# A change to a kernel

A Trainium2 kernel in raw Bass. Each change is traced through the code before it is run; then its result is given, and at the end why.

## The inputs

From the reference program:

~~~python
kernel_name = 'mk_gnn_preln_d2_gnn_r32_2545f6'
~~~

The reference program's inputs, by name, type and shape:

~~~text
x: float32 [3125, 64]
src: int32 [103125]
dst: int32 [103125]
edge_weight: float32 [103125]
node_vec: float32 [3125]
L0_gnn_w11: float32 [64, 64]
L0_gnn_b11: float32 [64]
L0_gnn_w12: float32 [64, 64]
L0_gnn_b12: float32 [64]
L0_gnn_w21: float32 [64, 128]
L0_gnn_b21: float32 [128]
L0_gnn_w22: float32 [128, 64]
L0_gnn_b22: float32 [64]
L0_gnn_w31: float32 [64, 64]
L0_gnn_b31: float32 [64]
L0_gnn_w32: float32 [64, 64]
L0_gnn_b32: float32 [64]
L1_gnn_init_w: float32 [64, 128]
L1_gnn_init_b: float32 [128]
L1_gnn_te_w1: float32 [128, 128]
L1_gnn_te_b1: float32 [128]
L1_gnn_te_w2: float32 [128, 128]
L1_gnn_te_b2: float32 [128]
L1_gnn_gat_w0: float32 [128, 256]
L1_gnn_att_src0: float32 [8, 32]
L1_gnn_att_dst0: float32 [8, 32]
L1_gnn_gat_b0: float32 [256]
L1_gnn_adj_w0: float32 [128, 256]
L1_gnn_adj_b0: float32 [256]
L1_gnn_bn_g0: float32 [256]
L1_gnn_bn_b0: float32 [256]
L1_gnn_gat_w1: float32 [256, 256]
L1_gnn_att_src1: float32 [8, 32]
L1_gnn_att_dst1: float32 [8, 32]
L1_gnn_gat_b1: float32 [256]
L1_gnn_adj_w1: float32 [256, 256]
L1_gnn_adj_b1: float32 [256]
L1_gnn_bn_g1: float32 [256]
L1_gnn_bn_b1: float32 [256]
L1_gnn_gat_w2: float32 [256, 128]
L1_gnn_att_src2: float32 [8, 16]
L1_gnn_att_dst2: float32 [8, 16]
L1_gnn_gat_b2: float32 [128]
L1_gnn_adj_w2: float32 [256, 128]
L1_gnn_adj_b2: float32 [128]
L1_gnn_bn_g2: float32 [128]
L1_gnn_bn_b2: float32 [128]
L1_gnn_out_w: float32 [128, 64]
L1_gnn_out_b: float32 [64]
~~~

## The kernel

This version passes the check below. Parts that the changes do not touch are left out, as marked.

~~~python
from contextlib import ExitStack
import numpy as np
import concourse.bass as bass
from concourse import mybir
F32, I32, BF16 = mybir.dt.float32, mybir.dt.int32, mybir.dt.bfloat16
ALU, ACT, AX = mybir.AluOpType, mybir.ActivationFunctionType, mybir.AxisListType
R_MAX = bass.bass_isa.ReduceOp.max
P = 128
N = 3125
E = 103125
D = 64
LD = 128
HEADS = 8
TILES = -(-N // P)
T = TILES + 1
NP = T * P
LAST = N - (TILES - 1) * P
PAD = NP
BLOCK = 64
EP = -(-E // (P * 2)) * P * 2
EC = EP // P
BLOCKS = EP // BLOCK
SLOTS = 4
PER_BLOCK = BLOCK // SLOTS
DVE_TILES = T // 2
SORT_TILES = EP // P
RING = 6
TILE_AT = SLOTS
CHUNK = TILE_AT + 1
CHUNKS = E // SLOTS + T + PER_BLOCK * T + RING
# ... lines 31 to 34 left out
PAIR = 2
STEPS = T // PAIR
# ... lines 37 to 41 left out
NA = TILES * P
NODE_STRIPS = [(n, min(STRIP, NA - n)) for n in range(0, NA, STRIP)]
# ... lines 44 to 49 left out
PI_MID = float(np.float32(np.round((TWO_PI - PI_HI) * 2.0**20) / 2.0**20))
PI_LO = float(np.float32(TWO_PI - PI_HI - PI_MID))
ROUND = 12582912.0
class Chain:
    def __init__(self, eng, sem):
        self.eng, self.sem, self.n = eng, sem, 0
# ... lines 56 to 65 left out
    def reset(self):
        if self.n:
            self.eng.sem_inc(self.sem, -self.n)
        self.n = 0
def take(eng, sem, n=1):
    eng.wait_ge(sem, n)
    eng.sem_inc(sem, -n)
def program(nc, a, out, debug):
# ... lines 74 to 76 left out
    sw_d = dram("sw_d", (EP + 2 * BLOCK, 2))
    sdst_d = dram("sdst_d", (EP,), I32)
# ... lines 79 to 81 left out
    rec_d = dram("rec_d", (NP, 4))
    ell_d = dram("ell_d", (CHUNKS, P, CHUNK), I32)
    adj_t = dram("adj_t", (NA + BLOCK, NA))
# ... lines 85 to 87 left out
    with ExitStack() as ctx:
        def sb(name, shape, dt=F32):
            return ctx.enter_context(nc.sbuf_tensor(name, shape, dt))
        def sem(name):
            return ctx.enter_context(nc.semaphore(name))
# ... lines 93 to 125 left out
        src_i, w_f = rf[:, 0:EC].bitcast(I32), rf[:, EC:2 * EC]
        sw = rf[:, 2 * EC:4 * EC].rearrange("p (e c) -> p e c", c=2)
        dst_i = rf[:, 4 * EC:4 * EC + T * BLOCK].bitcast(I32).rearrange("p (t k) -> p t k", k=BLOCK)
        dst_f = af[:, 0:T * BLOCK].rearrange("p (t k) -> p t k", k=BLOCK)
        below = af[:, T * BLOCK:2 * T * BLOCK].rearrange("p (t k) -> p t k", k=BLOCK)
        tops_i = af[0:1, 2 * T * BLOCK:2 * T * BLOCK + BLOCKS].bitcast(I32)
        tops_f = xf[0:1, 0:BLOCKS]
        zeros = sb("zeros", [1, 4 * BLOCK])
        id_i, id_f = sb("id_i", [P, T], I32), sb("id_f", [P, T])
        slot_i, slot_f = sb("slot_i", [P, BLOCK], I32), sb("slot_f", [P, BLOCK])
        cnt, blk, rp, rp1 = (sb(n, [P, T]) for n in ("cnt", "blk", "rp", "rp1"))
        blk_i, rank_i = sb("blk_i", [P, T], I32), sb("rank_i", [P, T], I32)
        key, rank = sb("key", [P, T]), sb("rank", [P, T])
        dst_all, falls = xf[:, NP:NP + EC].bitcast(I32), xf[:, NP + EC:NP + 2 * EC]
        dst_next, unsorted = sb("dst_next", [P, 1], I32), sb("unsorted", [P, 1])
        sort_n, sort_i = sb("sort_n", [P, 1]), sb("sort_i", [P, 1], I32)
        later = sb("later", [P, P])
        edge_dst, edge_src = sb("edge_dst", [P, 1], I32), sb("edge_src", [P, 1], I32)
# ... lines 144 to 146 left out
        place_i, count_i, spare_i = (sb(n, [P, 1], I32) for n in ("place_i", "count_i", "spare_i"))
        count_to, next_place = sb("count_to", [P, 1], I32), sb("next_place", [P, 1])
        node_count, node_scan, node_start, node_sum = (sb(n, sh) for n, sh in (
            ("node_count", [P, T]), ("node_scan", [P, T]), ("node_start", [P, T]), ("node_sum", [P, 1])))
        tops_all, junk_a = af[:, 2 * T * BLOCK + BLOCKS:2 * T * BLOCK + 2 * BLOCKS], rf[:, 0:NP]
        tops_junk = rf[:, 4 * EC + T * BLOCK:4 * EC + T * BLOCK + BLOCKS]
        id_half, key_neg = sb("id_half", [P, T]), sb("key_neg", [P, T])
        cnt_a, rank_a = sb("cnt_a", [P, T]), sb("rank_a", [P, T])
        e_end = sb("e_end", [1, 1])
        rec = sb("rec", [P, T, 4])
        vec = sb("vec", [P, T])
        recs = sb("recs", [P, T, 4])
        node_i = sb("node_i", [P, T], I32)
        tmp_i, first_i = sb("tmp_i", [P, T], I32), sb("first_i", [P, T], I32)
        first_blk = sb("first_blk", [P, T + 1])
        blocks_f = sb("blocks_f", [P, T])
        bit, nbit = sb("bit", [P, 6, T]), sb("nbit", [P, 6, T])
        deg_max = sb("deg_max", [P, T])
        chunks_i, blocks_i = sb("chunks_i", [P, T], I32), sb("blocks_i", [P, T], I32)
        chunks_f, start_f, zero_t = (sb(n, [P, T]) for n in ("chunks_f", "start_f", "zero_t"))
        first_blk_at, block_start_i = sb("first_blk_at", [P, T]), sb("block_start_i", [P, T], I32)
        start_i, meta = sb("start_i", [P, T], I32), sb("meta", [P, 2], I32)
        at_blk, next_blk, left, blocks_left, is_last, tile_no = (
            sb(n, [P, 1]) for n in ("at_blk", "next_blk", "left", "blocks_left", "is_last", "tile_no"))
        pick_i = sb("pick_i", [P, 2], I32)
        pair = sb("pair", [P, 2, 2 * BLOCK])
# ... lines 173 to 179 stand in the diff
        ell = [sb(f"ell{u}", [P, CHUNK], I32) for u in range(RING)]
        rows_all = sb("rows_all", [P, max(RING * SLOTS * max(gat_row), 2 * BLOCK * BLOCK)])
        rows = [rows_all[:, u * SLOTS * max(gat_row):(u + 1) * SLOTS * max(gat_row)] for u in range(RING)]
        zero_rows = rows_all[:, 0:NP + 1 + P]
        same_w = rows_all[:, 0:BLOCK * BLOCK].rearrange("p (r q) -> p r q", q=BLOCK)
        adj_buf = [t[:, 0:2 * NA].rearrange("p (b n) -> p b n", n=NA) for t in (xf, rf)]
        h_st = [sb(f"h_st{u}", [P, 2, D]) for u in range(2)]
        agg_sb = rows_all[0:D, 0:NA]
        gin_mid = [rows_all[:, NP + u * STRIP:NP + (u + 1) * STRIP] for u in range(2)]
# ... lines 189 to 192 left out
        tile_kept = sb("tile_kept", [1, RING], I32)
        no_sums = sb("no_sums", [P, max(gat_row)])
        score = sb("score", [P, SLOTS, HEADS])
        lrel, ex_in = sb("lrel", [P, SLOTS + 1, HEADS]), sb("ex_in", [P, SLOTS + 1, HEADS])
        shrink = [sb(f"shrink{u}", [P, HEADS]) for u in range(RING)]
        x_st = [sb(f"x_st{u}", [P, 2 * PAIR * P]) for u in range(2)]
        row_st = [sb(f"row_st{u}", [P, PAIR, max(gat_row) + HEADS]) for u in range(2)]
        row_node = [sb(f"row_node{u}", [P, PAIR], I32) for u in range(2)]
# ... lines 201 to 206 left out
        A_ps = [[banks[:, 4 * u + b, :] for b in range(PAIR)] for u in range(2)]
# ... lines 208 to 219 left out
        order_known = {e: sem(f"order_known_{e}") for e in ("sp", "pool", "pe")}
# ... lines 221 to 232 left out
        pick_ready, pair_gathered = sem("pick_ready"), sem("pair_gathered")
        ell_ready, ell_stored, ell_free_new = sem("ell_ready"), sem("ell_stored"), sem("ell_free_new")
        pads_stored = sem("pads_stored")
        dve_chain, act_done, pool_chain = sem("dve_chain"), sem("act_done"), sem("pool_chain")
        ticks = {e: sem(f"ticks_{e}") for e in ("dve", "pool", "act")}
# ... lines 238 to 245 left out
        means_kept, bn_in, bn_done, silu_in, silu_done = (sem(n) for n in ("means_kept", "bn_in", "bn_done", "silu_in", "silu_done"))
        row_ready = sem("row_ready")
        row_stored = [[sem(f"row_stored{u}_{b}") for b in range(PAIR)] for u in range(2)]
        x_staged = sem("x_staged")
        xT_made = sem("xT_made")
        mid_made = [sem(f"mid_made{u}") for u in range(PAIR)]
        mid_copied = [sem(f"mid_copied{u}") for u in range(PAIR)]
        A_made = sem("A_made")
# ... lines 254 to 260 stand in the diff
        agg_made, agg_copied = sem("agg_made"), [sem(f"agg_copied{u}") for u in range(2)]
        h_ready = sem("h_ready")
        x1_ready, x1_stored = sem("x1_ready"), sem("x1_stored")
        ht_made, ht_copied, x0_made, x0_added = (sem(n) for n in ("ht_made", "ht_copied", "x0_made", "x0_added"))
        sqrt_in, sqrt_done, exp_in, exp_done = (sem(n) for n in ("sqrt_in", "sqrt_done", "exp_in", "exp_done"))
        sin_in, sin_done = sem("sin_in"), sem("sin_done")
        gat_w_ready = sem("gat_w_ready")
        fin_ready, out_stored = sem("fin_ready"), sem("out_stored")
        PREP_STORES = [[len(range((PAIR * u + b) or 2 * PAIR, T, 2 * PAIR)) * 16 for b in range(PAIR)] for u in range(2)]
        LOOP_STORES = [len(range(u, STEPS, 2)) * 16 for u in range(2)]
        SCATTERED = 16
        GROUP = 16 * SLOTS
        block = ctx.enter_context(nc.Block())
        def in_steps(eng, body):
            with eng.Fori(0, STEPS // 2) as it:
                for u in range(2):
                    body(it * 2 + u, u, it)
            body(STEPS - 1, 0, STEPS // 2)
        def plane(ap):
            return ap.rearrange("p a f -> p (a f)")
        @block.sync
        def _(sp):
# ... lines 283 to 285 left out
            def load_tops(dst):
                sp.dma_start(tops_i, dst.rearrange("(a b k) -> a b k", a=1, k=BLOCK)[:, :, 0], allow_slow_non_contiguous=True)\
# ... lines 288 to 295 left out
            sp.dma_start(sw_d[EP:EP + 2 * BLOCK, :].rearrange("(a e) c -> a (e c)", a=1), zeros[:, :]).then_inc(sw_stored, 16)
            sp.dma_start(cnt_d.rearrange("(a n) c -> a (n c)", a=1), zero_rows[0:1, :]).then_inc(count_zeroed, 16)
            take(sp, order_known["sp"])
            sort_tiles = sp.value_load(sort_i[0:1, 0:1], min_val=0, max_val=SORT_TILES)
            def sort_loads():
                with sp.Fori(0, sort_tiles) as it:
                    take(sp, sort_free)
                    at = bass.ds(it * P, P)
# ... lines 304 to 307 left out
            with sp.If(sort_tiles > 0):
# ... lines 309 to 319 left out
                sp.sem_inc(sort_free, 1)
# ... lines 321 to 327 left out
            for l in range(3):
                sp.dma_start(gat_tab[l][PAD:PAD + 1, :], pad_row[l][:, :]).then_inc(pads_stored, 16)
            take(sp, rp_ready)
            sp.dma_start(rp_d[0:NP].rearrange("(p t) -> p t", p=P), rp[:, :]).then_inc(rp_stored, 16)
            sp.dma_start(rp_d[NP:NP + 1].rearrange("(a b) -> a b", a=1), e_end[:, :]).then_inc(rp_stored, 16)
            sp.wait_ge(rp_stored, 32)
            sp.dma_start(rp1[:, :], rp_d[1:NP + 1].rearrange("(p t) -> p t", p=P)).then_inc(rp1_landed, 16)
            take(sp, key_ready)
            sp.dma_start(key_d.rearrange("(p t) -> p t", p=P), key[:, :]).then_inc(key_stored, 16)
            sp.wait_ge(key_stored, 16)
            sp.dma_start(key_all, key_d.partition_broadcast(P)).then_inc(key_landed, 16)
            sp.wait_ge(scattered, 16)
            for u in range(2):
                for b in range(PAIR):
                    sp.wait_ge(row_stored[u][b], PREP_STORES[u][b])
            sp.dma_start(recs[:, :, :], rec_d.rearrange("(t p) c -> p t c", p=P)).then_inc(recs_landed, 16)
            take(sp, meta_sp)
            with sp.Fori(0, T) as t:
                blocks = sp.value_load(blocks_i[0:1, bass.ds(t, 1)], min_val=1, max_val=BLOCKS + 1)
                start = sp.value_load(start_i[0:1, bass.ds(t, 1)], min_val=0, max_val=CHUNKS - PER_BLOCK)
                with sp.Fori(0, blocks) as s:
                    take(sp, ell_ready)
                    row = nc.s_assert_within(start + s * PER_BLOCK, 0, CHUNKS - PER_BLOCK,
                                             skip_runtime_bounds_check_because="CHUNKS has room for every tile's last block")
                    sp.dma_start(ell_d[bass.ds(row, PER_BLOCK), :, :].rearrange("k p c -> p k c"),
                                 ell_new[:, :, :]).then_inc(ell_stored, 16)
                    take(sp, ell_stored, 16)
                    sp.sem_inc(ell_free_new, 1)
            take(sp, adj_built)
            def load_adj(u, at):
                take(sp, adj_free[u])
                sp.dma_start(adj_buf[u], adj_t[bass.ds(at * (2 * P), 2 * P), :].rearrange("(b p) n -> p b n", p=P)).then_inc(adj_landed[u], 16)
            for l in range(3):
                load_adj(l % 2, 0)
                with sp.Fori(0, DOUBLES // 2 - 1) as it:
# ... lines 363 to 366 left out
                sp.dma_start(adj_buf[l % 2][:, 0, :], adj_t[NA - P:NA, :]).then_inc(adj_landed[l % 2], 16)
            take(sp, x1_ready)
            sp.dma_start(x1_d.rearrange("(t p) f -> p t f", p=P), x_res[:, :, :]).then_inc(x1_stored, 16)
            rounds = sp.value_load(meta[0:1, 0:1], min_val=1, max_val=CHUNKS // RING)
            for layer in range(3):
                with sp.Fori(0, rounds) as it:
                    for u in range(RING):
                        take(sp, ell_free)
                        sp.dma_start(ell[u][:, :], ell_d[bass.ds(it * RING + u, 1), :, :].rearrange("k p c -> (k p) c"))\
                          .then_inc(ell_landed[u], 16)
        @block.gpsimd
        def _(pool):
            g = nc.gpsimd
            chain = Chain(pool, pool_chain)
            def gather(dst, table, idx):
                return g.indirect_dma_start(out=dst, out_offset=None, in_=table,
                                            in_offset=bass.IndirectOffsetOnAxis(ap=idx, axis=0))
            def scatter(table, idx, data):
                return g.indirect_dma_start(out=table, out_offset=bass.IndirectOffsetOnAxis(ap=idx, axis=0),
                                            in_=data, in_offset=None)
            def add(table, idx, data):
                return g.indirect_dma_start(out=table, out_offset=bass.IndirectOffsetOnAxis(ap=idx, axis=0),
                                            in_=data, in_offset=None, compute_op=ALU.add)
            g.iota(id_i[:, :], pattern=[[1, T]], base=0, channel_multiplier=T).then_inc(iota_done, 1)
            g.iota(slot_i[:, :], pattern=[[1, BLOCK]], base=0, channel_multiplier=0).then_inc(iota_done, 1)
# ... lines 392 to 401 left out
            sort_tiles = pool.value_load(sort_i[0:1, 0:1], min_val=0, max_val=SORT_TILES)
            def sort_scatters(turns_before, placing):
                with pool.Fori(0, sort_tiles) as it:
# ... lines 405 to 407 left out
                    scatter(cnt_d, count_to[:, 0:1], next_place[:, :]).then_inc(counted, 16)
                    if placing:
                        scatter(sw_d, place_i[:, 0:1], edge_sw[:, :]).then_inc(placed, 16)
                        scatter(sdst_d.rearrange("(e a) -> e a", a=1), place_i[:, 0:1], edge_dst[:, :]).then_inc(placed, 16)
                        pool.wait_ge(placed, (it + 1) * 32)
                    pool.wait_ge(counted, (it + turns_before + 1) * 16)
                    pool.sem_inc(ticks["pool"], 1)
                    pool.sem_inc(sort_free, 1)
            with pool.If(sort_tiles > 0):
                sort_scatters(0, False)
                sort_scatters(sort_tiles, True)
            pool.wait_ge(dst_copied, 16)
            take(pool, blk_ready)
            for t in range(T):
                gather(dst_i[:, t, :], sdst_d.rearrange("(b k) -> b k", k=BLOCK), blk_i[:, t:t + 1]).then_inc(dst_gathered, 16)
            take(pool, rec_ready)
            for t in range(T):
                scatter(rec_d, rank_i[:, t:t + 1], rec[:, t, :]).then_inc(row_stored[t // PAIR % 2][t % PAIR] if t else scattered, 16)
            take(pool, deg_ready)
            g.partition_all_reduce(deg_max[:, :], recs[:, :, 1], P, R_MAX).then_inc(deg_maxed, 1)
            take(pool, meta_pool)
            pool.wait_ge(sw_stored, 32)
            sw_blocks = sw_d.rearrange("(b k) c -> b (k c)", k=BLOCK)
            adj_cells = adj_t.rearrange("s (n a) -> (s n) a", a=1)
            def pick_blocks():
# ... lines 433 to 459 stand in the diff
            rounds = pool.value_load(meta[0:1, 0:1], min_val=1, max_val=CHUNKS // RING)
            pool.wait_ge(pads_stored, 3 * 16)
            def chunk_gathers(layer, table, width):
                with pool.Fori(0, rounds) as it:
                    for u in range(RING):
                        take(pool, ell_landed[u], 16)
                        pool.sem_inc(tile_known, 1)
                        take(pool, rows_free)
                        for r in range(SLOTS):
                            gather(rows[u][:, r * width:(r + 1) * width], table, ell[u][:, r:r + 1])\
                                .then_inc(rows_landed[u], 16)
            def store_rows(table, width):
                def store(step, u, turn):
                    for b in range(PAIR):
                        take(pool, row_ready)
                        scatter(table, row_node[u][:, b:b + 1], row_st[u][:, b, 0:width]).then_inc(row_stored[u][b], 16)
                in_steps(pool, store)
            def rows_all_stored(loops):
                for u in range(2):
                    for b in range(PAIR):
                        pool.wait_ge(row_stored[u][b], PREP_STORES[u][b] + LOOP_STORES[u] * loops)
# ... lines 481 to 487 left out
            for t in range(TILES):
                take(pool, fin_ready)
                n = P if t < TILES - 1 else LAST
                scatter(out, node_i[0:n, t:t + 1], x_res[0:n, t, :]).then_inc(out_stored, 16)
            pool.wait_ge(out_stored, 16 * TILES)
        @block.scalar
        def _(act):
# ... lines 495 to 497 left out
            def zero_adj(fills):
                for n in fills:
                    high = min((n + 1) * P, NA + BLOCK)
                    act.dma_start(adj_t[n * P:high, :], zero_rows[0:high - n * P, 0:NA]).then_inc(adj_zeroed, 16)
# ... lines 502 to 504 left out
            s.activation(tops_all, tops_ps[:, 0:BLOCKS], ACT.Copy).then_inc(tops_copied, 1)
# ... lines 506 to 508 left out
            act.sem_inc(tops_counted, 1)
# ... lines 510 to 514 left out
            act.sem_inc(keys_counted, 1)
# ... lines 516 to 550 left out
            for l in range(3):
                m = GIN_MID[l]
                take(act, h_ready)
                def stage_h(u, at):
                    take(act, h_free[u])
                    s.activation(h_st[u][:, :, :], h_in[:, bass.ds(at * 2, 2), :], ACT.Copy).then_inc(h_staged[u], 1)
                stage_h(l % 2, 0)
                with act.Fori(0, DOUBLES // 2 - 1) as it:
# ... lines 559 to 566 left out
                for u in range(2):
                    take(act, h_free[u])
                    act.sem_inc(h_free[u], 1)
                act.sem_inc(adj_free[l % 2], 1)
                act.sem_inc(agg_made, 1)
# ... lines 572 to 592 left out
            for l in range(3):
                width, c = gat_row[l], head[l]
                def keep_rows(step, u, turn):
                    take(act, A_made)
                    for b in range(PAIR):
                        act.wait_ge(row_stored[u][b], turn * 16 + (LOOP_STORES[u] * l + PREP_STORES[u][b]))
                        act.sem_inc(ticks["act"], 1)
                        s.activation(row_st[u][:, b, 0:width + HEADS], A_ps[u][b][:, 0:width + HEADS], ACT.Copy).then_inc(row_made, 1)
                        s.activation(row_node[u][:, b:b + 1], recs[:, bass.ds(step * PAIR + b, 1), 2], ACT.Copy).then_inc(row_ready, 1)
# ... lines 602 to 609 left out
                with act.Fori(0, rounds) as it:
                    for u in range(RING):
                        take(act, exp_in)
                        s.activation(shrink[u][:, :], ex_in[:, SLOTS, :], ACT.Exp)
                        s.activation(rows[u][:, 0:SLOTS * width].rearrange("p (r h q) -> p r h q", h=HEADS, q=c + 1)[:, :, :, c],
                                     ex_in[:, 0:SLOTS, :], ACT.Exp).then_inc(exp_done, 1)
# ... lines 616 to 640 left out
        def _(pe):
# ... lines 642 to 666 left out
            for l in range(3):
# ... lines 668 to 705 left out
                for u in range(2):
                    take(pe, B_free[u])
                    pe.sem_inc(B_free[u], 1)
                if l == 2:
# ... lines 710 to 720 left out
                    for u in range(2):
                        take(pe, B_free[u])
                        pe.sem_inc(B_free[u], 1)
# ... lines 724 to 737 left out
            for l in range(3):
# ... lines 739 to 760 left out
                with pe.Fori(0, rounds) as it:
                    for u in range(RING):
# ... lines 763 to 768 left out
                        pe.sem_inc(sum_made, 1)
                        pe.sem_inc(rows_free, 1)
# ... lines 771 to 786 left out
        def _(dve):
            v = nc.vector
            link = Chain(dve, dve_chain)
            def signal(sm, n=1):
                dve.sem_inc(sm, n)
# ... lines 792 to 803 left out
            v.memset(zero_t[:, :], 0.0)
            v.memset(e_end[:, :], float(E))
# ... lines 806 to 810 left out
            link(v.tensor_reduce(unsorted[:, :], falls[:, 0:EC - 1], AX.X, ALU.max))
# ... lines 812 to 816 left out
            v.tensor_copy(slot_f[:, :], slot_i[:, :])
# ... lines 818 to 825 left out
            link(v.tensor_scalar(sort_n[:, :], unsorted[:, :], float(SORT_TILES), None, ALU.mult))
# ... lines 827 to 830 left out
            sort_tiles = dve.value_load(sort_i[0:1, 0:1], min_val=0, max_val=SORT_TILES)
            link.reset()
            def sort_places(turns_before):
                with dve.Fori(0, sort_tiles) as it:
# ... lines 835 to 837 left out
                    link(v.tensor_scalar(edge_key[:, :], edge_key[:, :], float(NP), None, ALU.min))
                    v.tensor_copy(key_wide[:, :], edge_key[:, 0:1].to_broadcast([P, P]))
# ... lines 840 to 843 left out
                    link(v.tensor_scalar(key_same[:, :], twin_ps, edge_key[:, 0:1], None, ALU.is_equal))
                    link(v.tensor_reduce(twins[:, :], key_same[:, :], AX.X, ALU.add))
                    link(v.tensor_tensor(key_same[:, :], key_same[:, :], later[:, :], ALU.mult))
                    link(v.tensor_reduce(later_twins[:, :], key_same[:, :], AX.X, ALU.add))
                    v.tensor_scalar(spare[:, :], later_twins[:, :], 0.0, None, ALU.is_gt)
                    link(v.tensor_tensor(next_place[:, :], spare_f[:, :], edge_key[:, :], ALU.subtract))
# ... lines 850 to 852 left out
                    signal(ticks["dve"])
                    link(v.tensor_tensor(next_place[:, :], place[:, :], twins[:, :], ALU.add))
                    link(v.tensor_tensor(place[:, :], next_place[:, :], later_twins[:, :], ALU.subtract))
# ... lines 856 to 858 left out
                    link.reset()
            with dve.If(sort_tiles > 0):
                sort_places(0)
                take(dve, counts_landed, 16)
                link(v.tensor_tensor_scan(node_scan[:, :], zero_t[:, :], node_count[:, :], 0.0, ALU.add, ALU.add))
                link(v.tensor_copy(node_sum[:, :], node_scan[:, T - 1:T]))
                signal(key_ready_to_spread)
                link(v.tensor_tensor(node_scan[:, :], node_scan[:, :], node_count[:, :], ALU.subtract))
# ... lines 867 to 869 left out
                link.reset()
# ... lines 871 to 873 left out
                link.reset()
# ... lines 875 to 886 left out
            v.tensor_scalar(dump[:, :], slot_f[:, :], float(NA), None, ALU.add)
            link(v.tensor_tensor(before[:, :, :], slot_f[:, :].unsqueeze(1).to_broadcast([P, BLOCK, BLOCK]),
                                 slot_f[:, :].unsqueeze(2).to_broadcast([P, BLOCK, BLOCK]), ALU.is_lt))
            dve.wait_ge(tops_copied, 1)
            for t in range(DVE_TILES):
                link(v.tensor_scalar(junk[:, 0:BLOCKS], tops_all, id_f[:, t:t + 1], None, ALU.is_lt, ALU.add,
                                     accum_out=cnt[:, t:t + 1]))
            take(dve, tops_counted)
            link(v.tensor_scalar(cnt[:, DVE_TILES:], cnt_a[:, DVE_TILES:], float(BLOCKS), 0.5, ALU.add, ALU.mult))
# ... lines 896 to 900 left out
            link(v.tensor_tensor(below, dst_f, id_f[:, :].unsqueeze(2).to_broadcast([P, T, BLOCK]), ALU.is_lt))
            link(v.tensor_reduce(cnt[:, :], below, AX.X, ALU.add))
            link(v.scalar_tensor_tensor(rp[:, :], blk[:, :], float(BLOCK), cnt[:, :], ALU.mult, ALU.add))
            signal(rp_ready)
            dve.wait_ge(rp1_landed, 16)
            v.tensor_copy(rec[:, :, 0], rp[:, :])
            v.tensor_copy(rec[:, :, 2], id_f[:, :])
            link(v.tensor_tensor(rec[:, :, 1], rp1[:, :], rp[:, :], ALU.subtract))
            link(v.tensor_scalar(key[:, :], rec[:, :, 1], 4095.0, 4096.0, ALU.min, ALU.mult))
            link(v.tensor_tensor(key[:, :], key[:, :], id_f[:, :], ALU.subtract))
# ... lines 911 to 917 left out
            link(v.tensor_scalar(rank[:, DVE_TILES:], rank_a[:, DVE_TILES:], float(NP - 1), 0.5, ALU.add, ALU.mult))
            dve.wait_ge(vec_landed, 16)
            v.tensor_copy(rec[:, :, 3], vec[:, :])
            link(v.tensor_copy(rank_i[:, :], rank[:, :]))
# ... lines 922 to 924 left out
            link(v.tensor_copy(node_i[:, :], recs[:, :, 2]))
            link(v.tensor_copy(first_i[:, :], recs[:, :, 0]))
            link(v.tensor_scalar(tmp_i[:, :], first_i[:, :], 6, None, ALU.arith_shift_right))
            v.memset(first_blk[:, T:], 0.0)
            link(v.tensor_copy(first_blk[:, 0:T], tmp_i[:, :]))
            for b in range(6):
                link(v.tensor_scalar(tmp_i[:, :], first_i[:, :], b, 1, ALU.arith_shift_right, ALU.bitwise_and))
                link(v.tensor_copy(bit[:, b, :], tmp_i[:, :]))
            link(v.tensor_scalar(nbit[:, :, :], bit[:, :, :], -1.0, 1.0, ALU.mult, ALU.add))
            take(dve, deg_maxed)
            def ceil_div(dst, shift):
                link(v.tensor_scalar(chunks_f[:, :], deg_max[:, :], float((1 << shift) - 1), None, ALU.add))
                link(v.tensor_copy(tmp_i[:, :], chunks_f[:, :]))
                link(v.tensor_scalar(dst, tmp_i[:, :], shift, None, ALU.arith_shift_right))
            def starts(dst, counts):
                link(v.tensor_copy(chunks_f[:, :], counts))
                link(v.tensor_tensor_scan(start_f[:, :], zero_t[:, :], chunks_f[:, :], 0.0, ALU.add, ALU.add))
                v.tensor_scalar(cnt[:, 0:1], start_f[:, T - 1:T], (RING - 1) / 2, 1.0 / RING, ALU.add, ALU.mult)
                link(v.tensor_tensor(first_blk_at[:, :], start_f[:, :], chunks_f[:, :], ALU.subtract))
                link(v.tensor_copy(dst, first_blk_at[:, :]))
            ceil_div(blocks_i[:, :], 6)
            link(v.tensor_copy(chunks_f[:, :], blocks_i[:, :]))
            link(v.tensor_scalar(blocks_f[:, :], chunks_f[:, :], 1.0, None, ALU.max))
            link(v.tensor_copy(blocks_i[:, :], blocks_f[:, :]))
            starts(block_start_i[:, :], blocks_i[:, :])
            ceil_div(chunks_i[:, :], SLOTS.bit_length() - 1)
            starts(start_i[:, :], chunks_i[:, :])
            link(v.tensor_scalar(cnt[:, 0:1], cnt[:, 0:1], ROUND, None, ALU.add))
            link(v.tensor_scalar(cnt[:, 0:1], cnt[:, 0:1], -ROUND, None, ALU.add))
            v.tensor_copy(meta[:, 1:2], start_f[:, T - 1:T])
            link(v.tensor_copy(meta[:, 0:1], cnt[:, 0:1]))
            signal(meta_sp)
            signal(meta_pool)
            link(v.memset(tile_no[:, :], 0.0))
            def pick():
                v.tensor_scalar(pick_i[:, 0:1], at_blk[:, :], float(BLOCKS), None, ALU.min)
                link(v.tensor_scalar(pick_i[:, 1:2], at_blk[:, :], 1.0, float(BLOCKS), ALU.add, ALU.min))
                signal(pick_ready)
            link(v.tensor_copy(at_blk[:, :], first_blk[:, 0:1]))
            pick()
            dve.wait_ge(ident_done, 1)
            link(v.tensor_tensor(turn.rearrange("p (t n) -> p t n", n=P), ident[:, :].unsqueeze(1).to_broadcast([P, T, P]),
                                 recs[:, :, 3].unsqueeze(2).to_broadcast([P, T, P]), ALU.mult))
            signal(diag_ready)
# ... lines 969 to 1028 stand in the diff
                link(v.tensor_reduce(ln_a[:, :], x_res[:, :, :], AX.X, ALU.add))
                link(v.tensor_scalar(ln_a[:, :], ln_a[:, :], 1.0 / D, None, ALU.mult))
                centred, square = (room[:, n * T * D:(n + 1) * T * D].rearrange("p (t f) -> p t f", f=D) for n in range(2))
                link(v.tensor_tensor(centred, x_res[:, :, :], spread(ln_a), ALU.subtract))
                link(v.tensor_tensor(square, centred, centred, ALU.mult))
                link(v.tensor_reduce(ln_a[:, :], square, AX.X, ALU.add))
                link(v.tensor_scalar(ln_b[:, :], ln_a[:, :], 1.0 / D, LN_EPS, ALU.mult, ALU.add))
                signal(sqrt_in)
                take(dve, sqrt_done)
# ... lines 1038 to 1062 left out
            for l in range(3):
                c = head[l]
                for j in range(kin[l]):
                    rows_w = gat_w[l][:, j, 0:gat_row[l]].rearrange("p (h q) -> p h q", h=HEADS)
                    by_head = x_st[0][:, 0:GAT_OUT[l]].rearrange("p (h c) -> p h c", h=HEADS)
                    for e, to in enumerate((rows_w[:, :, c], gat_w[l][:, j, gat_row[l]:])):
                        link(v.tensor_tensor(by_head, rows_w[:, :, 0:c], att[l][:, e, :].rearrange("p (h c) -> p h c", h=HEADS), ALU.mult))
                        link(v.tensor_reduce(to, by_head, AX.X, ALU.add))
                link(v.tensor_tensor(gat_b[l][:, :], gat_b[l][:, :], adj_b[l][:, :], ALU.add))
            signal(gat_w_ready)
            rounds = dve.value_load(meta[0:1, 0:1], min_val=1, max_val=CHUNKS // RING)
            link.reset()
            def chunk_tile(u):
                return dve.value_load(ell[u][0:1, TILE_AT:TILE_AT + 1], min_val=0, max_val=T - 1)
            def in_turn(first, second):
                first(0, 0)
                link.reset()
                with dve.Fori(0, STEPS // 2) as it:
# ... lines 1081 to 1083 left out
                    link.reset()
                second(STEPS - 1, 0)
                link.reset()
            def tiles_of(t, step):
                return t[:, bass.ds(step * PAIR, PAIR), :]
            def columns_of(t, k, step):
                return t[:, 0:k, bass.ds(step * (PAIR * P), PAIR * P)]
            def halves(x, k):
                return x[:, 0:k * PAIR * P].rearrange("p (k n) -> p k n", k=k)
            def tile_of(t, tile):
                return plane(t[:, bass.ds(tile, 1), :])
            for l in range(3):
# ... lines 1096 to 1099 left out
                for i, (n, width) in enumerate(NODE_STRIPS):
# ... lines 1101 to 1103 left out
                    bias = b2[l][:, :].unsqueeze(1).to_broadcast([P, k, D])
# ... lines 1105 to 1112 left out
                link.reset()
# ... lines 1114 to 1121 left out
            link.reset()
            for l in range(3):
# ... lines 1124 to 1131 left out
                def keep_rows(step, u):
                    take(dve, row_made, PAIR)
# ... lines 1134 to 1139 left out
                link.reset()
                def shrink_sums(u, tile):
                    at = sums[:, bass.ds(tile, 1), :].rearrange("p a (h q) -> p (a h) q", h=HEADS)
                    return link.mark(v.tensor_tensor(at, at, shrink[u][:, :].unsqueeze(2).to_broadcast([P, HEADS, c + 1]), ALU.mult))
# ... lines 1144 to 1151 left out
                def kept_tile(u):
                    return dve.value_load(tile_kept[0:1, u:u + 1], min_val=0, max_val=T - 1)
# ... lines 1154 to 1156 left out
                link.reset()
                with dve.Fori(0, rounds) as it:
                    tiles, row_h = [], [rows[u][:, 0:SLOTS * width].rearrange("p (r h q) -> p r h q", h=HEADS, q=c + 1) for u in range(RING)]
                    def weigh(u, tile):
                        dve.wait_ge(rows_landed[u], (it + rounds * l + 1) * GROUP)
                        signal(ticks["dve"])
                        now, before_u = bass.ds(tile, 1), (u - LAG) % RING
                        v.tensor_copy(lrel[:, SLOTS, :], plane(m_all[:, now, :]))
                        scored = link.mark(v.tensor_tensor(score[:, :, :], row_h[u][:, :, :, c],
                                                           sd[:, now, :].to_broadcast([P, SLOTS, HEADS]), ALU.add))
# ... lines 1167 to 1169 left out
                        bent = link.mark(v.scalar_tensor_tensor(lrel[:, 0:SLOTS, :], score[:, :, :], LRELU_SLOPE, score[:, :, :], ALU.mult, ALU.max))
                        if u >= RING - LAG:
                            link.mark(v.tensor_copy(tile_kept[0:1, u:u + 1], ell[u][0:1, TILE_AT:TILE_AT + 1]))
                        added = add_sums(before_u, was, shrunk)
                        link.wait(bent)
                        top = link.mark(v.tensor_reduce(plane(m_all[:, now, :]), lrel[:, :, :].rearrange("p r h -> p h r"), AX.X, ALU.max))
# ... lines 1176 to 1254 left out
~~~

## The check

Each version is built for the chip and then run in the instruction-level simulator with its race detector on. The run must end, and the outputs must be finite and agree with the reference within bounds. A version can fail by a data race, a semaphore race, a deadlock, NaN or inf, wrong values, a read of memory that it has not written, or a refusal by the build. The simulator fills memory that was never written with NaN and refuses most reads of bytes that still belong to an earlier tile.

## Change 1, to the kernel above

~~~diff
--- before.py
+++ after.py
@@ -173,7 +173,7 @@
         shift_a, shift_b = sb("shift_a", [P, 4 * BLOCK]), sb("shift_b", [P, 4 * BLOCK])
         valid, srcv, dump = sb("valid", [P, BLOCK]), sb("srcv", [P, BLOCK]), sb("dump", [P, BLOCK])
         adj_row, adj_w_new, w_valid, repeats = (sb(n, [P, BLOCK]) for n in ("adj_row", "adj_w_new", "w_valid", "repeats"))
-        post_i, post_w = sb("post_i", [P, BLOCK], I32), sb("post_w", [P, BLOCK])
+        post_i, post_w = sb("post_i", [P, 2, BLOCK], I32), sb("post_w", [P, 2, BLOCK])
         before = sb("before", [P, BLOCK, BLOCK], BF16)
         same = sb("same", [P, BLOCK, BLOCK], BF16)
         ell_new = sb("ell_new", [P, PER_BLOCK, CHUNK], I32)
@@ -254,7 +254,8 @@
         B_made = [sem(f"B_made{u}") for u in range(PAIR)]
         B_free = [sem(f"B_free{u}") for u in range(PAIR)]
         zeros_ready, zero_rows_ready, adj_zeroed, x_landed = (sem(n) for n in ("zeros_ready", "zero_rows_ready", "adj_zeroed", "x_landed"))
-        post_ready, post_free, scattered, adj_built = sem("post_ready"), sem("post_free"), sem("scattered"), sem("adj_built")
+        post_ready, post_free, post_again, scattered, adj_built = (
+            sem(n) for n in ("post_ready", "post_free", "post_again", "scattered", "adj_built"))
         diag_ready, vec_spread, vec_copied = sem("diag_ready"), sem("vec_spread"), sem("vec_copied")
         adj_landed, adj_free = ([sem(f"{n}{u}") for u in range(2)] for n in ("adj_landed", "adj_free"))
         h_staged, h_free = ([sem(f"{n}{u}") for u in range(2)] for n in ("h_staged", "h_free"))
@@ -433,27 +434,34 @@
                 take(pool, pick_ready)
                 for j in range(2):
                     gather(pair[:, j, :], sw_blocks, pick_i[:, j:j + 1]).then_inc(pair_gathered, 16)
-            def send_block(send, chunks_left):
+            def send_block(u, send, chunks_left):
                 for j in range(PER_BLOCK):
                     with pool.If(chunks_left > j):
                         for r in range(j * SLOTS, (j + 1) * SLOTS):
-                            send(adj_cells, post_i[:, r:r + 1], post_w[:, r:r + 1]).then_inc(scattered, 16)
+                            send(adj_cells, post_i[:, u, r:r + 1], post_w[:, u, r:r + 1]).then_inc(scattered, 16)
+            def scatters_done(chunks):
+                pool.wait_ge(scattered, chunks * GROUP + SCATTERED)
+                pool.sem_inc(ticks["pool"], 1)
             pick_blocks()
             pool.wait_ge(adj_zeroed, 16 * ZERO_FILLS)
-            with pool.Fori(0, T) as t:
-                blocks = pool.value_load(blocks_i[0:1, bass.ds(t, 1)], min_val=1, max_val=BLOCKS + 1)
-                start = pool.value_load(start_i[0:1, bass.ds(t, 1)], min_val=0, max_val=CHUNKS - PER_BLOCK)
-                chunks = pool.value_load(chunks_i[0:1, bass.ds(t, 1)], min_val=0, max_val=CHUNKS)
-                with pool.Fori(0, blocks) as s:
-                    pick_blocks()
-                    pool.wait_ge(scattered, (start + s * PER_BLOCK) * GROUP + SCATTERED)
-                    pool.sem_inc(ticks["pool"], 1)
-                    pool.sem_inc(post_free, 1)
-                    take(pool, post_ready)
-                    with pool.If(s < 1):
-                        send_block(scatter, chunks - s * PER_BLOCK)
-                    with pool.If(s > 0):
-                        send_block(add, chunks - s * PER_BLOCK)
+            with pool.Fori(0, T // 2) as pair_of:
+                for u in range(2):
+                    t = pair_of * 2 + u
+                    blocks = pool.value_load(blocks_i[0:1, bass.ds(t, 1)], min_val=1, max_val=BLOCKS + 1)
+                    start = pool.value_load(start_i[0:1, bass.ds(t, 1)], min_val=0, max_val=CHUNKS - PER_BLOCK)
+                    chunks = pool.value_load(chunks_i[0:1, bass.ds(t, 1)], min_val=0, max_val=CHUNKS)
+                    with pool.Fori(0, blocks) as s:
+                        pick_blocks()
+                        with pool.If(s < 1):
+                            take(pool, post_ready)
+                            send_block(u, scatter, chunks - s * PER_BLOCK)
+                            scatters_done(start)
+                            pool.sem_inc(post_free, 1)
+                        with pool.If(s > 0):
+                            scatters_done(start + s * PER_BLOCK)
+                            pool.sem_inc(post_again, 1)
+                            take(pool, post_ready)
+                            send_block(u, add, chunks - s * PER_BLOCK)
             chunks = pool.value_load(meta[0:1, 1:2], min_val=0, max_val=CHUNKS)
             pool.wait_ge(scattered, chunks * GROUP + SCATTERED)
             pool.sem_inc(adj_built, 1)
@@ -969,60 +977,66 @@
             dve.wait_ge(count_zeroed, 16)
             dve.wait_ge(adj_zeroed, 16 * ZERO_FILLS)
             link.reset()
-            with dve.Fori(0, T) as t:
-                v.tensor_copy(blocks_left[:, :], blocks_f[:, bass.ds(t, 1)])
-                link(v.tensor_copy(left[:, :], recs[:, bass.ds(t, 1), 1]))
-                blocks = dve.value_load(blocks_i[0:1, bass.ds(t, 1)], min_val=1, max_val=BLOCKS + 1)
-                block_start = dve.value_load(block_start_i[0:1, bass.ds(t, 1)], min_val=0, max_val=BLOCKS + T)
-                link.reset()
-                with dve.Fori(0, blocks) as s:
-                    link(v.tensor_scalar(blocks_left[:, :], blocks_left[:, :], -1.0, None, ALU.add))
-                    v.tensor_scalar(is_last[:, :], blocks_left[:, :], 0.0, None, ALU.is_le)
-                    v.tensor_scalar(next_blk[:, :], at_blk[:, :], 1.0, None, ALU.add)
-                    link(v.tensor_scalar(valid[:, :], slot_f[:, :], left[:, 0:1], None, ALU.is_lt))
-                    link(v.tensor_tensor(at_blk[:, :], first_blk[:, bass.ds(t + 1, 1)], next_blk[:, :], ALU.subtract))
-                    link(v.scalar_tensor_tensor(at_blk[:, :], at_blk[:, :], is_last[:, 0:1], next_blk[:, :], ALU.mult, ALU.add))
-                    dve.wait_ge(pair_gathered, (block_start + s) * 32 + 32)
-                    signal(ticks["dve"])
-                    cur = pair[:, :, :].rearrange("p j n -> p (j n)")
-                    for b in range(5, -1, -1):
-                        keep = BLOCK + (1 << b) - 1
-                        by = 2 << b
-                        link(v.tensor_scalar(shift_a[:, 0:2 * keep], cur[:, 0:2 * keep], nbit[:, b, bass.ds(t, 1)], None, ALU.mult))
-                        link(v.scalar_tensor_tensor(shift_b[:, 0:2 * keep], cur[:, by:by + 2 * keep], bit[:, b, bass.ds(t, 1)],
-                                                    shift_a[:, 0:2 * keep], ALU.mult, ALU.add))
-                        if b == 5:
-                            pick()
-                        cur = shift_b
-                    sw_now = shift_b[:, 0:2 * BLOCK].rearrange("p (e c) -> p e c", c=2)
-                    take(dve, ell_free_new)
-                    v.tensor_tensor(w_valid[:, :], sw_now[:, :, 1], valid[:, :], ALU.mult)
-                    link(v.scalar_tensor_tensor(srcv[:, :], sw_now[:, :, 0], float(-PAD), valid[:, :], ALU.add, ALU.mult))
-                    v.tensor_scalar(ell_new[:, :, 0:SLOTS], srcv[:, :].rearrange("p (k r) -> p k r", r=SLOTS), float(PAD), None, ALU.add)
-                    v.tensor_copy(ell_new[:, :, TILE_AT], tile_no[:, :].to_broadcast([P, PER_BLOCK]))
-                    link(v.tensor_tensor(adj_row[:, :], sw_now[:, :, 0], dump[:, :], ALU.subtract))
-                    signal(ell_ready)
-                    link(v.tensor_tensor(adj_row[:, :], adj_row[:, :], valid[:, :], ALU.mult))
-                    link(v.tensor_tensor(adj_row[:, :], adj_row[:, :], dump[:, :], ALU.add))
-                    square = [P, BLOCK, BLOCK]
-                    link(v.tensor_tensor(same[:, :, :], adj_row[:, :].unsqueeze(1).to_broadcast(square),
-                                         adj_row[:, :].unsqueeze(2).to_broadcast(square), ALU.is_equal))
-                    link(v.tensor_tensor(same_w, same[:, :, :], w_valid[:, :].unsqueeze(1).to_broadcast(square), ALU.mult))
-                    link(v.tensor_reduce(adj_w_new[:, :], same_w, AX.X, ALU.add))
-                    link(v.tensor_tensor(same[:, :, :], same[:, :, :], before[:, :, :], ALU.mult))
-                    link(v.tensor_reduce(repeats[:, :], same[:, :, :], AX.X, ALU.max))
-                    link(v.tensor_tensor(srcv[:, :], dump[:, :], adj_row[:, :], ALU.subtract))
-                    link(v.tensor_tensor(srcv[:, :], srcv[:, :], repeats[:, :], ALU.mult))
-                    link(v.tensor_tensor(adj_row[:, :], srcv[:, :], adj_row[:, :], ALU.add))
-                    link(v.tensor_scalar(adj_row[:, :], adj_row[:, :], float(NA), recs[:, bass.ds(t, 1), 2], ALU.mult, ALU.add))
-                    take(dve, post_free)
-                    v.tensor_copy(post_i[:, :], adj_row[:, :])
-                    v.tensor_copy(post_w[:, :], adj_w_new[:, :])
-                    link(v.tensor_scalar(left[:, :], left[:, :], float(-BLOCK), None, ALU.add))
-                    signal(post_ready)
+            signal(post_free)
+            with dve.Fori(0, T // 2) as pair_of:
+                with dve.Fori(0, 2) as turn_of:
+                    t = pair_of * 2 + turn_of
+                    v.tensor_copy(blocks_left[:, :], blocks_f[:, bass.ds(t, 1)])
+                    link(v.tensor_copy(left[:, :], recs[:, bass.ds(t, 1), 1]))
+                    blocks = dve.value_load(blocks_i[0:1, bass.ds(t, 1)], min_val=1, max_val=BLOCKS + 1)
+                    block_start = dve.value_load(block_start_i[0:1, bass.ds(t, 1)], min_val=0, max_val=BLOCKS + T)
                     link.reset()
-                link(v.tensor_scalar(tile_no[:, :], tile_no[:, :], 1.0, None, ALU.add))
-                link.reset()
+                    with dve.Fori(0, blocks) as s:
+                        link(v.tensor_scalar(blocks_left[:, :], blocks_left[:, :], -1.0, None, ALU.add))
+                        v.tensor_scalar(is_last[:, :], blocks_left[:, :], 0.0, None, ALU.is_le)
+                        v.tensor_scalar(next_blk[:, :], at_blk[:, :], 1.0, None, ALU.add)
+                        link(v.tensor_scalar(valid[:, :], slot_f[:, :], left[:, 0:1], None, ALU.is_lt))
+                        link(v.tensor_tensor(at_blk[:, :], first_blk[:, bass.ds(t + 1, 1)], next_blk[:, :], ALU.subtract))
+                        link(v.scalar_tensor_tensor(at_blk[:, :], at_blk[:, :], is_last[:, 0:1], next_blk[:, :], ALU.mult, ALU.add))
+                        dve.wait_ge(pair_gathered, (block_start + s) * 32 + 32)
+                        signal(ticks["dve"])
+                        cur = pair[:, :, :].rearrange("p j n -> p (j n)")
+                        for b in range(5, -1, -1):
+                            keep = BLOCK + (1 << b) - 1
+                            by = 2 << b
+                            link(v.tensor_scalar(shift_a[:, 0:2 * keep], cur[:, 0:2 * keep], nbit[:, b, bass.ds(t, 1)], None, ALU.mult))
+                            link(v.scalar_tensor_tensor(shift_b[:, 0:2 * keep], cur[:, by:by + 2 * keep], bit[:, b, bass.ds(t, 1)],
+                                                        shift_a[:, 0:2 * keep], ALU.mult, ALU.add))
+                            if b == 5:
+                                pick()
+                            cur = shift_b
+                        sw_now = shift_b[:, 0:2 * BLOCK].rearrange("p (e c) -> p e c", c=2)
+                        take(dve, ell_free_new)
+                        v.tensor_tensor(w_valid[:, :], sw_now[:, :, 1], valid[:, :], ALU.mult)
+                        link(v.scalar_tensor_tensor(srcv[:, :], sw_now[:, :, 0], float(-PAD), valid[:, :], ALU.add, ALU.mult))
+                        v.tensor_scalar(ell_new[:, :, 0:SLOTS], srcv[:, :].rearrange("p (k r) -> p k r", r=SLOTS), float(PAD), None, ALU.add)
+                        v.tensor_copy(ell_new[:, :, TILE_AT], tile_no[:, :].to_broadcast([P, PER_BLOCK]))
+                        link(v.tensor_tensor(adj_row[:, :], sw_now[:, :, 0], dump[:, :], ALU.subtract))
+                        signal(ell_ready)
+                        link(v.tensor_tensor(adj_row[:, :], adj_row[:, :], valid[:, :], ALU.mult))
+                        link(v.tensor_tensor(adj_row[:, :], adj_row[:, :], dump[:, :], ALU.add))
+                        square = [P, BLOCK, BLOCK]
+                        link(v.tensor_tensor(same[:, :, :], adj_row[:, :].unsqueeze(1).to_broadcast(square),
+                                             adj_row[:, :].unsqueeze(2).to_broadcast(square), ALU.is_equal))
+                        link(v.tensor_tensor(same_w, same[:, :, :], w_valid[:, :].unsqueeze(1).to_broadcast(square), ALU.mult))
+                        link(v.tensor_reduce(adj_w_new[:, :], same_w, AX.X, ALU.add))
+                        link(v.tensor_tensor(same[:, :, :], same[:, :, :], before[:, :, :], ALU.mult))
+                        link(v.tensor_reduce(repeats[:, :], same[:, :, :], AX.X, ALU.max))
+                        link(v.tensor_tensor(srcv[:, :], dump[:, :], adj_row[:, :], ALU.subtract))
+                        link(v.tensor_tensor(srcv[:, :], srcv[:, :], repeats[:, :], ALU.mult))
+                        link(v.tensor_tensor(adj_row[:, :], srcv[:, :], adj_row[:, :], ALU.add))
+                        link(v.tensor_scalar(adj_row[:, :], adj_row[:, :], float(NA), recs[:, bass.ds(t, 1), 2], ALU.mult, ALU.add))
+                        with dve.If(s < 1):
+                            take(dve, post_free)
+                        with dve.If(s > 0):
+                            take(dve, post_again)
+                        v.tensor_copy(plane(post_i[:, bass.ds(turn_of, 1), :]), adj_row[:, :])
+                        v.tensor_copy(plane(post_w[:, bass.ds(turn_of, 1), :]), adj_w_new[:, :])
+                        link(v.tensor_scalar(left[:, :], left[:, :], float(-BLOCK), None, ALU.add))
+                        signal(post_ready)
+                        link.reset()
+                    link(v.tensor_scalar(tile_no[:, :], tile_no[:, :], 1.0, None, ALU.add))
+                    link.reset()
             def layernorm(dst, room):
                 def spread(s):
                     return s[:, :].unsqueeze(2).to_broadcast([P, T, D])
~~~

### Trace

1. Inventory of the diff, in order.
- Tensors: `post_i` and `post_w` go from [P, BLOCK] to [P, 2, BLOCK]. That adds 256 B each, 512 B per partition.
- Semaphores: `post_again` joins `post_ready`, `post_free`, `scattered` and `adj_built`.
- Pool helpers: `send_block` gains `u` and indexes `post_i[:, u, r:r + 1]`. `scatters_done(chunks)` holds the `scattered` wait and the `ticks["pool"]` increment.
- Pool loop: `Fori(0, T // 2)` with an unrolled `u`. At s = 0 the order becomes take `post_ready`, send, wait, release `post_free`. At s > 0 it is wait, release `post_again`, take `post_ready`, send.
- DVE: an initial `signal(post_free)` and nested Foris with `t = pair_of * 2 + turn_of`. The take is chosen by `s`, and the writes go to half `turn_of`.

2. Trip counts. N = 3125 gives TILES = 25 and T = 26, so T // 2 = 13 and t runs over 0..25 on both engines. At t = 25, `first_blk[:, bass.ds(t + 1, 1)]` reads column 26 of T + 1 = 27, which `v.memset(first_blk[:, T:], 0.0)` writes. Every tile is visited, since T = 26 is even.

3. Shapes and space. `plane(post_i[:, bass.ds(turn_of, 1), :])` is [P, 1, 64] flattened to [P, 64], matching `adj_row`. The Pool offset `post_i[:, u, r:r + 1]` is [P, 1], as before. Both halves are in SBUF with 4-byte elements. The DVE writes only half t % 2 and the Pool reads half u = t % 2 after `take(pool, post_ready)`, so no unwritten half is read. Other allocations are left out, so the SBUF total cannot be formed, and 512 B is small.

4. Can the handshakes deadlock? The DVE sets `post_free` to 1. At tile 0, s = 0 it takes that, writes half 0 and signals `post_ready`. The Pool does `pick_blocks()`, takes `post_ready`, sends, waits for `scattered` ≥ start(0)·GROUP + 16 = 16 (the prep scatter for t = 0, already waited for by SP), and increments `post_free`. If tile 0 has a second block, the DVE waits on `post_again`. The Pool first needs `pick_ready`, which the DVE gives in the b == 5 branch before its take. It then waits for all scatters issued so far and releases `post_again`. Each tile takes `post_free` once and gives it once, and each later block does so with `post_again`. One `post_free` remains at the end, which no printed line waits on. No cycle appears.

5. Do the small semaphores race? The Pool's `post_free` increment for tile t comes after `take(pool, post_ready)` for tile t. The DVE gave that signal only after its own `post_free` take for tile t, so no increment arrives between a wait and its decrement. `post_ready` is signalled again only after `post_free` or `post_again`, and the Pool gives both after taking the previous `post_ready`. (At s > 0, `post_again` precedes the current take but follows the previous one.) These counts stay at 0 or 1.

6. Pair gathers. The DVE waits for (block_start + s)·32 + 32, the full count of everything issued. The next `pick()` comes only after that wait, so at most one pair is in flight and no later increment can fill the count. That discipline is unchanged.

7. Is the moved `scattered` wait still exact? In the old loop the wait for (start + s·PER_BLOCK)·GROUP + 16 stood before the block's send. Everything issued by then was exactly that total, so only one set of increments could meet it. The new s = 0 branch is `take(pool, post_ready)`, `send_block(u, scatter, ...)`, `scatters_done(start)`. The send comes first and increments the same `scattered`.

8. Numbers by hand, with GROUP = 16·4 = 64. Suppose tiles 0, 1 and 2 have one block of 12 chunks each, so start is 0, 12, 24.
- Tile 0: the Pool sends 48 scatters (+768) from half 0 and waits for ≥ 16, which already holds. `post_free` goes up with all 48 possibly in flight.
- Tile 1: the DVE writes half 1, and the Pool sends 48 more. The count can now reach 16 + 1536 = 1552. The Pool waits for ≥ 12·64 + 16 = 784, meant as "tile 0 has landed".
- Increments from tile 0 and tile 1 both feed that count. Forty-seven scatters of tile 0 plus one of tile 1 give 16 + 768 = 784, and partial increments of many mixtures do too.
- Tile 2: the DVE takes that `post_free` and overwrites half 0.

9. Could queue order make the count sound? All scatters are issued by Pool `indirect_dma_start` and run on up to 16 SDMA engines that finish independently. The Trainium skill's DMA page says that when two in-flight DMAs share a semaphore, a cumulative wait may pass before the earlier has landed, because early completions of the later one fill the count. It calls for one semaphore per in-flight slot. Here two halves are in flight and there is one `scattered`. The kernel follows the per-slot form elsewhere: `row_stored[u][b]`, `rows_landed[u]`, `ell_landed[u]`.

10. Does another wait close it? Between tile 0's send and tile 1's send with one block each stand `pick_blocks()` and `take(pool, post_ready)`. `pick_blocks` takes `pick_ready`, and neither concerns `scattered`. For a tile with two blocks, the s = 1 wait covers start + 16 chunks, all issued by then, and is exact. Its add is then sent and stays in flight when the next tile's s = 0 send is issued, so the mix recurs at the next `scatters_done(start)`. Only a tile with zero chunks sends nothing and escapes. E / N = 33 edges per node, so the real tiles have several chunks.

11. Remaining places. An add at s > 0 follows the landing of the plain scatter on the same cells, since its wait is exact. Scatters of adjacent tiles use different node columns (`recs[..., 2]`), so their cells are distinct even when they overlap. The final wait on `chunks * GROUP + SCATTERED` is the full total, so `adj_built` is sound.

12. Weighing. Protocol balance, shapes and trip counts hold. The fault is the `scattered` wait after the new send: different increments can meet it from tile 1 on, whatever the timing. The forecast is a semaphore race.

Verdict before the run: it fails with a semaphore race (chance of passing: 8 in 100).

### Result

The version failed with a semaphore race.

~~~text
SemaphoreRace: Pool (I-1717) waits for semaphore $213 scattered >= 976, which can be met by Pool (I-860) (incremented it to 32), Pool (I-863) (incremented it to 48), Pool (I-866) (incremented it to 64), Pool (I-869) (incremented it to 80), Pool (I-876) (incremented it to 96), Pool (I-879) (incremented it to 112), Pool (I-882) (incremented it to 128), Pool (I-885) (incremented it to 144), Pool (I-892) (incremented it to 160), Pool (I-895) (incremented it to 176), Pool (I-898) (incremented it to 192), Pool (I-901) (incremented it to 208), Pool (I-908) (incremented it to 224), Pool (I-911) (incremented it to 240), Pool (I-914) (incremented it to 256), Pool (I-917) (incremented it to 272), Pool (I-924) (incremented it to 288), Pool (I-927) (incremented it to 304), Pool (I-930) (incremented it to 320), Pool (I-933) (incremented it to 336), Pool (I-940) (incremented it to 352), Pool (I-943) (i
~~~

## Trying a fix

Steps 7 to 9 found this fault. The Pool's wait for `scattered` >= 976 is `scatters_done(start)` with 15 chunks before it, 15·64 + 16, placed after the new `send_block`, so increments of both halves can meet it. The message is cut. Each half needs its own semaphore, waited for at its full count.

~~~diff
--- before.py
+++ after.py
@@ -257,4 +257,6 @@
         post_ready, post_free, post_again, scattered, adj_built = (
             sem(n) for n in ("post_ready", "post_free", "post_again", "scattered", "adj_built"))
+        scattered_odd = sem("scattered_odd")
+        scattered_by = [scattered, scattered_odd]
         diag_ready, vec_spread, vec_copied = sem("diag_ready"), sem("vec_spread"), sem("vec_copied")
         adj_landed, adj_free = ([sem(f"{n}{u}") for u in range(2)] for n in ("adj_landed", "adj_free"))
@@ -439,8 +441,13 @@
                     with pool.If(chunks_left > j):
                         for r in range(j * SLOTS, (j + 1) * SLOTS):
-                            send(adj_cells, post_i[:, u, r:r + 1], post_w[:, u, r:r + 1]).then_inc(scattered, 16)
-            def scatters_done(chunks):
-                pool.wait_ge(scattered, chunks * GROUP + SCATTERED)
+                            send(adj_cells, post_i[:, u, r:r + 1], post_w[:, u, r:r + 1]).then_inc(scattered_by[u], 16)
+            def scatters_done(u, chunks):
+                pool.wait_ge(scattered_by[u], chunks * GROUP + SCATTERED)
                 pool.sem_inc(ticks["pool"], 1)
+            def count_block(u, chunks_left):
+                for j in range(PER_BLOCK):
+                    with pool.If(chunks_left > j):
+                        pool.sem_inc(scattered_by[u], GROUP)
+            pool.sem_inc(scattered_odd, SCATTERED)
             pick_blocks()
             pool.wait_ge(adj_zeroed, 16 * ZERO_FILLS)
@@ -456,13 +463,15 @@
                             take(pool, post_ready)
                             send_block(u, scatter, chunks - s * PER_BLOCK)
-                            scatters_done(start)
+                            scatters_done(1 - u, start)
                             pool.sem_inc(post_free, 1)
                         with pool.If(s > 0):
-                            scatters_done(start + s * PER_BLOCK)
+                            scatters_done(u, start + s * PER_BLOCK)
                             pool.sem_inc(post_again, 1)
                             take(pool, post_ready)
                             send_block(u, add, chunks - s * PER_BLOCK)
+                        count_block(1 - u, chunks - s * PER_BLOCK)
             chunks = pool.value_load(meta[0:1, 1:2], min_val=0, max_val=CHUNKS)
-            pool.wait_ge(scattered, chunks * GROUP + SCATTERED)
+            for u in range(2):
+                pool.wait_ge(scattered_by[u], chunks * GROUP + SCATTERED)
             pool.sem_inc(adj_built, 1)
             rounds = pool.value_load(meta[0:1, 0:1], min_val=1, max_val=CHUNKS // RING)
~~~

Scatters now count on their half's semaphore. `count_block` adds the same chunks to the other one after its wait, while nothing of that half is in flight, so every threshold equals the whole total and the old `start` arithmetic holds. `post_free` follows the previous tile's landing, and one block still overlaps the next. Risks are one more semaphore, 64 more `If` blocks, an increment of 64, and a race hidden so far between adjacent tiles' scatters. These look small. Chance of passing: 80 in 100.

The patched version stopped with an error in the simulator.

~~~text
RuntimeError: Attempt to update semaphore #215 scattered_odd in software dma but it must start at 0 and instead its value is 976
~~~

### A second try, on top of the first

The first try's cause stands: its waits were never refuted. Its patch fell short. The message says that `scattered_odd` must be 0 when a software DMA first updates it, and it is 976: 16 from `pool.sem_inc(scattered_odd, SCATTERED)` plus 15·64 from `count_block` after tile 0. The Trainium skill's page "DMA: Bandwidth & Descriptors" asks the same: dedicate the semaphore to the DMA and have it at 0 at first use. A repair must let only scatters raise either count, so thresholds need chunk totals per half. The DVE can scan `chunks_i` with the other half's columns cleared, before it signals `meta_pool`. The Pool then waits for its half's earlier chunks, with `SCATTERED` added only on `scattered`, which the prep scatter of tile 0 raised.

~~~diff
--- before.py
+++ after.py
@@ -175,4 +175,5 @@
         adj_row, adj_w_new, w_valid, repeats = (sb(n, [P, BLOCK]) for n in ("adj_row", "adj_w_new", "w_valid", "repeats"))
         post_i, post_w = sb("post_i", [P, 2, BLOCK], I32), sb("post_w", [P, 2, BLOCK])
+        start_half = [sb(f"start_half{u}", [P, T + 1], I32) for u in range(2)]
         before = sb("before", [P, BLOCK, BLOCK], BF16)
         same = sb("same", [P, BLOCK, BLOCK], BF16)
@@ -443,11 +444,6 @@
                             send(adj_cells, post_i[:, u, r:r + 1], post_w[:, u, r:r + 1]).then_inc(scattered_by[u], 16)
             def scatters_done(u, chunks):
-                pool.wait_ge(scattered_by[u], chunks * GROUP + SCATTERED)
+                pool.wait_ge(scattered_by[u], chunks * GROUP + (0 if u else SCATTERED))
                 pool.sem_inc(ticks["pool"], 1)
-            def count_block(u, chunks_left):
-                for j in range(PER_BLOCK):
-                    with pool.If(chunks_left > j):
-                        pool.sem_inc(scattered_by[u], GROUP)
-            pool.sem_inc(scattered_odd, SCATTERED)
             pick_blocks()
             pool.wait_ge(adj_zeroed, 16 * ZERO_FILLS)
@@ -456,5 +452,6 @@
                     t = pair_of * 2 + u
                     blocks = pool.value_load(blocks_i[0:1, bass.ds(t, 1)], min_val=1, max_val=BLOCKS + 1)
-                    start = pool.value_load(start_i[0:1, bass.ds(t, 1)], min_val=0, max_val=CHUNKS - PER_BLOCK)
+                    mine = pool.value_load(start_half[u][0:1, bass.ds(t, 1)], min_val=0, max_val=CHUNKS - PER_BLOCK)
+                    others = pool.value_load(start_half[1 - u][0:1, bass.ds(t, 1)], min_val=0, max_val=CHUNKS - PER_BLOCK)
                     chunks = pool.value_load(chunks_i[0:1, bass.ds(t, 1)], min_val=0, max_val=CHUNKS)
                     with pool.Fori(0, blocks) as s:
@@ -463,15 +460,14 @@
                             take(pool, post_ready)
                             send_block(u, scatter, chunks - s * PER_BLOCK)
-                            scatters_done(1 - u, start)
+                            scatters_done(1 - u, others)
                             pool.sem_inc(post_free, 1)
                         with pool.If(s > 0):
-                            scatters_done(u, start + s * PER_BLOCK)
+                            scatters_done(u, mine + s * PER_BLOCK)
                             pool.sem_inc(post_again, 1)
                             take(pool, post_ready)
                             send_block(u, add, chunks - s * PER_BLOCK)
-                        count_block(1 - u, chunks - s * PER_BLOCK)
-            chunks = pool.value_load(meta[0:1, 1:2], min_val=0, max_val=CHUNKS)
             for u in range(2):
-                pool.wait_ge(scattered_by[u], chunks * GROUP + SCATTERED)
+                chunks = pool.value_load(start_half[u][0:1, T:T + 1], min_val=0, max_val=CHUNKS)
+                pool.wait_ge(scattered_by[u], chunks * GROUP + (0 if u else SCATTERED))
             pool.sem_inc(adj_built, 1)
             rounds = pool.value_load(meta[0:1, 0:1], min_val=1, max_val=CHUNKS // RING)
@@ -971,4 +967,11 @@
             v.tensor_copy(meta[:, 1:2], start_f[:, T - 1:T])
             link(v.tensor_copy(meta[:, 0:1], cnt[:, 0:1]))
+            for u in range(2):
+                link(v.tensor_copy(chunks_f[:, :], chunks_i[:, :]))
+                link(v.memset(chunks_f[:, :].rearrange("p (t k) -> p t k", k=2)[:, :, 1 - u], 0.0))
+                link(v.tensor_tensor_scan(start_f[:, :], zero_t[:, :], chunks_f[:, :], 0.0, ALU.add, ALU.add))
+                link(v.tensor_tensor(first_blk_at[:, :], start_f[:, :], chunks_f[:, :], ALU.subtract))
+                link(v.tensor_copy(start_half[u][:, 0:T], first_blk_at[:, :]))
+                link(v.tensor_copy(start_half[u][:, T:T + 1], start_f[:, T - 1:T]))
             signal(meta_sp)
             signal(meta_pool)
~~~

Only scatters now raise the two counts, and `scattered_odd` is 0 at its first one. Each threshold is the sum of all chunks sent on that half, so no other increments can meet it. T = 26 is even, as the rearrange needs. The two tensors add 27·4·2 = 216 B per partition. Remaining risks are the wait for 0 at tile 0, one more loaded register per tile, and an untested overlap of adjacent tiles' scatters. Chance of passing: 82 in 100.

The patched version passed the check.

The run confirms that the patched waits pass the check; it was not run on a chip. The patch cures the fault and keeps the overlap, for 216 B per partition and extra DVE scans. "64 more `If` blocks" was 32, from 16 in each of two unrolled halves. "waits for its half's earlier chunks" fits `s > 0`; at `s < 1` the Pool waits for the other half's. "must let only scatters raise either count" exceeds the message, which asks for 0 at first use.

## Why change 1 failed

The deciding rule comes from the code and the Trainium skill's DMA page: a cumulative DMA wait is exact only if every increment beyond its total is ordered after the wait, or after the increments that it counts. In the passing kernel the wait stood before the send, so it was.

The first try's run showed a second rule: a semaphore that a software DMA updates must be 0 at its first such update. Padding a fresh semaphore by hand before then breaks it.

On a chip the wait could pass early. The page reports stale data when two in-flight DMAs share a semaphore. Here `post_free` could go up under an unfinished scatter (not run).

The trace in hindsight. The forecast was right. Steps 7 to 9 decided it: the send before the wait, both feeding `scattered`, and no order between DMA completions. Step 5 is false about `post_ready` for a tile with more than one block. The Pool gives `post_free` in the `s < 1` branch, before it takes the `post_ready` of that tile's later blocks. The DVE can therefore take `post_free` for the next tile and signal `post_ready` again while the last one is untaken, so that count can reach 2. This is safe, since the later increment follows the one that the wait counts, and the patched version keeps the same order of these signals. Step 8 supposed 12 chunks and got 784; the run had 15, with the same arithmetic. The result settles that the checker reports the ambiguous wait. The patched version orders the overwrite of a half by the exact wait on that half's semaphore. Step 3's SBUF total rested on left-out lines, but the kernel reached the simulator, so space did not refuse it.

To carry over. When double buffering moves a cumulative DMA wait behind the next send, check that every increment beyond the waited total is ordered after the wait or after the increments that it counts. If one is not, a way that keeps the overlap is to give each half its own semaphore and its own running total. A semaphore that a software DMA raises must be 0 when it first does so.
